# A change to a kernel

A Trainium2 kernel in raw Bass. Each change is traced through the code before it is run; then its result is given, and at the end why.

## The kernel

This version passes the check below. Parts that the changes do not touch are left out, as marked.

~~~python
from contextlib import ExitStack
import concourse.bass as bass
from concourse import mybir
from concourse.alu_op_type import AluOpType as ALU
ACT = mybir.ActivationFunctionType
AX = mybir.AxisListType
F32 = mybir.dt.float32
I32 = mybir.dt.int32
BF16 = mybir.dt.bfloat16
P = 128
C = 64
J = 4
F = J * C
TG = 8
GE = TG * P
SLOTS = 4
WINDOW = 80
EPS = 1e-5
WEIGHT_PARTS = (("w_lin", 2 * P), ("w_self", 2 * P), ("w_back", 2 * P), ("w_m1", P), ("w_m2", P), ("w_m3", P),
                ("w_m4", 2 * F), ("poly0", 5), ("poly1", 4), ("affine", 3))
WEIGHT_COLUMNS = sum(width for _name, width in WEIGHT_PARTS)
class Shapes:
    def __init__(self, nodes, edges):
# ... lines 24 to 26 left out
        self.half = self.pairs * P
        self.rows = 2 * self.half
        self.second = nodes - self.half
# ... lines 30 to 34 left out
def at_least(engine, semaphore, value):
    if isinstance(value, int) and value <= 0:
        return
    engine.wait_ge(semaphore, value)
def clear(engine, passed):
    engine.sem_inc(passed, 1)
def run_steps(engine, step, steps, extra):
    first = 2 * SLOTS
    last = steps - SLOTS
    for g in range(min(first, steps)):
        step(g // SLOTS, g % SLOTS)
    if last > first:
        with engine.Fori(first // SLOTS, last // SLOTS) as i:
            for u in range(SLOTS):
                step(i, u)
    for g in range(max(last, first), steps + extra):
        step(g // SLOTS, g % SLOTS)
def in_pairs(engine, step, count, begin=0):
    bodies = count // 2
    for n in range(begin, min(4, count)):
        step(n // 2, n % 2)
    if bodies > 3:
        with engine.Fori(2, bodies - 1) as i:
            for s in range(2):
                step(i, s)
    for n in range(max(4, 2 * (bodies - 1)), count):
        step(n // 2, n % 2)
def slot_of(i, u, ahead=0):
    return i + (u + ahead) // SLOTS, (u + ahead) % SLOTS
def build(nc, x_cm, src_idx, dst_pt, dst_rows, first_dst, sh_in, rbf_in, w_up_dram, table_dram, out, sizes):
    sz = sizes
    G = sz.groups
    with ExitStack() as top:
        def sem(name):
            return top.enter_context(nc.semaphore(name))
        def keep(name, shape, dt=F32):
            return top.enter_context(nc.sbuf_tensor(name, shape, dt))
        up_dram = nc.dram_tensor("up_rows", (sz.rows, F), F32, kind="Internal").ap()
        sums_dram = nc.dram_tensor("message_sums", (sz.sum_rows, F), F32, kind="Internal").ap()
        identity = keep("identity", [P, P])
        fold_halves = keep("fold_halves", [P, P])
        x = keep("x", [P, J, sz.half])
        w_up = keep("w_up", [P, 2, P])
        table = keep("table", [P, WEIGHT_COLUMNS])
        at = 0
        parts = {}
        for name, width in WEIGHT_PARTS:
            parts[name] = table[:, at:at + width]
            at += width
        w_m4 = parts["w_m4"]
        zeros = keep("zeros", [P, F])
        eps_col = keep("eps_col", [P, 1])
# ... lines 87 to 95 left out
        with ExitStack() as ctx:
            def sb(name, shape, dt=F32):
                return ctx.enter_context(nc.sbuf_tensor(name, shape, dt))
# ... lines 99 to 104 left out
            x_ring = [sb(f"x_ring{s}", [P, J, CH * P]) for s in range(2)]
            rows_f = sb("rows_f", [P, G])
            far = sb("far", [P, 4])
            up_sb = [sb(f"up_sb{s}", [P, CH, 2, J, C]) for s in range(2)]
            up_ps = [[ctx.enter_context(nc.psum_tensor(f"up_ps{s}_{q}", [P, J, 2, C], F32))
# ... lines 110 to 125 left out
            def _(sp):
                sp.dma_start(w_up[:, :, :].rearrange("p v c -> p (v c)"), w_up_dram).then_inc(w_up_in, 16)
                def load(i, s):
                    k = 2 * i + s
                    at_least(sp, up_done, CH * (k - 1))
                    at_least(sp, x_kept, k - 1)
                    sp.dma_start(x_ring[s][:, :, :],
                                 x_cm[:, :, bass.ds(k * (CH * P), CH * P)]).then_inc(x_in[s], 16)
                load(0, 0)
                load(0, 1)
                sp.dma_start(dst_i[:, :], dst_pt).then_inc(dst_in, 16)
                sp.dma_start(base_i[:, :], first_dst.to_broadcast([P, G])).then_inc(dst_in, 16)
                sp.dma_start(table[:, :], table_dram).then_inc(table_in, 16)
                in_pairs(sp, load, chunks, 2)
                for s in range(2):
                    sp.wait_ge(up_out[s], 32 * ((chunks + 1 - s) // 2))
            @block.gpsimd
            def _(pool):
                nc.gpsimd.memset(identity[:, :], 0.0).then_inc(patterns, 1)
# ... lines 145 to 148 left out
                nc.gpsimd.affine_select(out=identity[:, :], in_=identity[:, :], compare_op=ALU.not_equal,
# ... lines 150 to 155 left out
            def _(act):
                def project(i, s):
                    k = 2 * i + s
                    at_least(act, up_out[s], 32 * i)
# ... lines 160 to 164 left out
                    for h in range(2):
                        act.dma_start(
                            up_dram[bass.ds(k * (CH * P) + h * sz.half, CH * P), :]
# ... lines 168 to 170 left out
                in_pairs(act, project, chunks)
            @block.vector
            def _(dve):
                nc.vector.memset(zeros[:, :], 0.0)
                nc.vector.memset(ones[:, :], 1.0)
                nc.vector.memset(eps_col[:, :], EPS).then_inc(dve_step, 1)
                def keep_nodes(i, s):
                    k = 2 * i + s
                    dve.wait_ge(x_in[s], 16 * (i + 1))
                    nc.vector.tensor_copy(x[:, :, bass.ds(k * (CH * P), CH * P)],
                                          x_ring[s][:, :, :]).then_inc(x_kept, 1)
                def patterns_and_fold():
# ... lines 183 to 185 left out
                    for h in range(2):
                        cols = slice(h * C, (h + 1) * C)
                        nc.vector.tensor_tensor(fold_halves[:, cols], identity[:, 0:C], identity[:, C:P], ALU.add)
                def relative_destinations():
                    dve.wait_ge(dst_in, 32)
                    nc.vector.tensor_copy(base_f[:, :], base_i[:, :]).then_inc(dve_step, 1)
                    nc.vector.tensor_tensor(rel[:, :].rearrange("p (g t) -> p g t", t=TG),
                                            dst_i[:, :].rearrange("p (g t) -> p g t", t=TG),
                                            base_i[:, :].unsqueeze(2).to_broadcast([P, G, TG]), ALU.subtract)
# ... lines 195 to 199 left out
                def find_misfits():
                    nc.vector.tensor_reduce(far[:, 0:1], rel[:, :], AX.X, ALU.max)
                    nc.vector.tensor_reduce(far[:, 1:2], rel[:, :], AX.X, ALU.min).then_inc(dve_step, 1)
# ... lines 203 to 207 left out
                def scale_dot_weights():
                    dve.wait_ge(table_in, 16)
                    for h in range(2):
                        dots = w_m4[:, h * F + 2 * C:h * F + 3 * C]
                        nc.vector.tensor_scalar(dots, dots, float(3.0 ** -0.5), None, ALU.mult).then_inc(dve_step, 1)
# ... lines 213 to 218 left out
                in_pairs(dve, keep_nodes, chunks, len(stages))
# ... lines 220 to 224 left out
            def _(pe):
                pe.wait_ge(w_up_in, 16)
                def project(i, s):
                    k = 2 * i + s
                    pe.wait_ge(x_in[s], 16 * (i + 1))
                    at_least(pe, copied, CH * (k - 1))
                    for q in range(CH):
                        for j in range(J):
                            last = nc.tensor.matmul(up_ps[s][q][:, j, :, :],
                                                    x_ring[s][:, j, q * P:(q + 1) * P],
                                                    w_up[:, min(j, 1), :], start=True, stop=True)
                        last.then_inc(up_done, 1)
                in_pairs(pe, project, chunks)
                pe.wait_ge(far_made, 1)
                nc.tensor.matmul(count_ps[:, :], ones[:, :], far[:, 0:1], start=True, stop=True).then_inc(counted, 1)
        for general in (False, True):
            edges(nc, sz, general, up_dram, sums_dram, src_idx, dst_rows, sh_in, rbf_in,
                  parts, zeros, zeroed, lane_row, lane_col, lower, rel, base_f, window_rows, misfit)
        node_phase(nc, sz, x, sums_dram, out, identity, fold_halves, parts, eps_col)
def edges(nc, sz, general, up_dram, sums_dram, src_idx, dst_rows, sh_in, rbf_in,
          parts, zeros, zeroed, lane_row, lane_col, lower, rel, base_f, window_rows, misfit):
    G = sz.groups
# ... lines 247 to 254 left out
    w_m1, w_m2, w_m3, w_m4 = parts["w_m1"][0:32, :], parts["w_m2"], parts["w_m3"], parts["w_m4"]
    with ExitStack() as ctx:
        def sb(name, shape, dt=F32):
            return ctx.enter_context(nc.sbuf_tensor(tag + name, shape, dt))
        def ps(name, shape):
            return ctx.enter_context(nc.psum_tensor(tag + name, shape, F32))
        def sem(name):
            return ctx.enter_context(nc.semaphore(tag + name))
        idx = [sb(f"idx{s}", [P, TG], I32) for s in range(SLOTS)]
        sh = [sb(f"sh{s}", [P, TG, 4]) for s in range(SLOTS)]
        rbf = [sb(f"rbf{s}", [32, 4 * P]) for s in range(SLOTS)]
        X = [sb(f"X{s}", [P, TG, C + F]) for s in range(SLOTS)]
# ... lines 267 to 269 left out
        scaled = [sb(f"scaled{s}", [P, TG, 2, C]) for s in range(2)]
        dots = [sb(f"dots{s}", [P, TG, 3, C]) for s in range(2)]
        dot01 = sb("dot01", [P, TG, C])
        part = sb("part", [P, TG, 5, C])
        msg = [sb(f"msg{s}", [P, TG, J, C]) for s in range(2)]
        hot = [sb(f"hot{s}", [P, TG, window]) for s in range(2)]
        sums = [sb(f"sums{s}", [window, F]) for s in range(2)]
# ... lines 277 to 280 left out
            before = sb("before", [P, TG, P], BF16)
# ... lines 282 to 286 left out
        tpw_ps = [ps(f"tpw_ps{b}", [P, 2, J, C]) for b in range(4)]
        sum_ps = [ps(f"sum_ps{b}", [window, F]) for b in range(2)]
        loaded = [sem(f"loaded{s}") for s in range(SLOTS)]
        gathered = [sem(f"gathered{s}") for s in range(SLOTS)]
        mm1, mm2, mm3 = sem("mm1"), sem("mm2"), sem("mm3")
# ... lines 292 to 297 stand in the diff
        hot_done = sem("hot_done")
        cross_done = sem("cross_done")
        own_done = sem("own_done")
        msg_done = sem("msg_done")
# ... lines 302 to 309 left out
        n_in = 4 if general else 3
        def chosen(engine):
            count = engine.value_load(misfit[0:1, 0:1], min_val=0, max_val=P)
            return engine.If(count > 0 if general else count < 1)
        @block.sync
        def _(sp):
            def step(i, u):
                g = SLOTS * i + u
                static = isinstance(g, int)
                if not (static and g >= G):
                    load(g, i, u)
                if static and g < SLOTS:
                    per = sz.sum_rows // P
                    part = slice(g * per // SLOTS, (g + 1) * per // SLOTS)
                    sp.dma_start(sums_dram.rearrange("(p r) f -> p r f", p=P)[:, part, :],
                                 zeros[:, :].unsqueeze(1).to_broadcast([P, part.stop - part.start, F]),
                                 ).then_inc(zeroed, 16)
                if not general and not (static and not 0 <= g - rows_lag < G):
                    at_least(sp, scattered, 16 * (g - rows_lag - SLOTS + 1))
                    sp.dma_start(sums_at[u][:, :],
                                 window_rows[0:window, bass.ds(g - rows_lag, 1)]).then_inc(rows_in[u], 16)
            def load(g, i, u):
                at_least(sp, msg_done, g - SLOTS + 1)
                sp.dma_start(idx[u][:, :], src_idx[bass.ds(g * P, P), :]).then_inc(loaded[u], 16)
                sp.dma_start(rbf[u][:, :], rbf_in[bass.ds(g * 32, 32), :]).then_inc(loaded[u], 16)
                sp.dma_start(sh[u][:, :, :].rearrange("p t k -> p (t k)"),
                             sh_in[bass.ds(g * P, P), :]).then_inc(loaded[u], 16)
                if general:
                    sp.dma_start(drow_i[u][:, :],
                                 dst_rows[bass.ds(g, 1), :].to_broadcast([P, GE])).then_inc(loaded[u], 16)
            with chosen(sp):
                run_steps(sp, step, G, 0 if general else rows_lag)
                sp.wait_ge(scattered, 16 * G * per_group)
        @block.gpsimd
        def _(pool):
            def step(i, u):
                g = SLOTS * i + u
                static = isinstance(g, int)
                if not (static and g >= G):
                    pool.wait_ge(loaded[u], 16 * n_in * (i + 1))
                    at_least(pool, msg_done, g - SLOTS + 1)
                    clear(pool, gathers_cleared)
                    for t in range(TG):
                        pool.indirect_dma_start(
                            out=X[u][:, t, C:C + F], out_offset=None, in_=up_dram[:, :],
                            in_offset=bass.IndirectOffsetOnAxis(ap=idx[u][:, t:t + 1], axis=0),
                        ).then_inc(gathered[u], 16)
                done = g - scatter_lag
                if static and not 0 <= done < G:
                    return
                before_i, before_u = slot_of(i, u, -scatter_lag)
                for t in range(per_group):
                    n = done * per_group + t
                    s = t % 2 if general else before_u % 2
                    at = sums_at[s if general else before_u]
# ... lines 365 to 367 left out
                    if static and n == 0:
                        pool.wait_ge(zeroed, 16 * SLOTS)
                    at_least(pool, scattered, 16 * n)
                    clear(pool, scatters_cleared)
                    pool.indirect_dma_start(
                        out=sums_dram[:, :],
                        out_offset=bass.IndirectOffsetOnAxis(ap=at[:, 0:1], axis=0),
                        in_=sums[s][:, :], in_offset=None, compute_op=ALU.add,
                    ).then_inc(scattered, 16)
            with chosen(pool):
                run_steps(pool, step, G, scatter_lag)
        @block.tensor
        def _(pe):
            def layer1(i, u):
                g = SLOTS * i + u
                pe.wait_ge(loaded[u], 16 * n_in * (i + 1))
                at_least(pe, act2, g)
# ... lines 385 to 394 left out
            def layer4(g, u, q):
                if q == 0:
                    pe.wait_ge(act3, g + 1)
                at_least(pe, part_done, 4 * g - 4 + q + 1)
                nc.tensor.matmul(tpw_ps[q][:, :, :, :], hid3[u % 2][:, q * P:(q + 1) * P],
                                 w_m4[:, :], start=True, stop=True).then_inc(mm4, 1)
            def reduce_group(g, u):
                pe.wait_ge(hot_done, g + 1)
                pe.wait_ge(msg_done, g + 1)
                if not general:
                    at_least(pe, sums_out, g - 1)
                for t in range(TG):
                    n = g * TG + t
                    if general:
                        at_least(pe, sums_out, 2 * (n - 1))
# ... lines 410 to 417 left out
            def step(i, u):
                g = SLOTS * i + u
                static = isinstance(g, int)
                ni, nu = slot_of(i, u, 1)
                ahead = not (static and g + 1 >= G)
                here = not (static and g >= G)
                if ahead:
# ... lines 425 to 428 left out
                if ahead:
# ... lines 430 to 433 left out
                if ahead:
                    layer3(ni, nu)
                if not (static and g < reduce_lag):
                    reduce_group(g - reduce_lag, (u - reduce_lag) % SLOTS)
            with chosen(pe):
# ... lines 439 to 441 left out
                run_steps(pe, step, G, reduce_lag)
        @block.scalar
        def _(act):
# ... lines 445 to 451 left out
            def scale_weights(g, u, q):
                if q == 0:
                    at_least(act, own_done, 2 * (g - 1))
                act.wait_ge(mm4, 4 * g + q + 1)
                for h in range(2):
                    t = q + 4 * h
                    done = nc.scalar.activation(scaled[u % 2][:, t, :, :], tpw_ps[q][:, h, 0:2, :],
                                                ACT.Copy, scale=sh[u][:, t, 0:1])
                done.then_inc(scaled_done, 1)
            def dot_products(i, u, tiles):
                g = SLOTS * i + u
                if tiles[0] == 0:
                    act.wait_ge(loaded[u], 16 * n_in * (i + 1))
                    act.wait_ge(gathered[u], 16 * TG * (i + 1))
                    at_least(act, u_done, g - 1)
                for t in tiles:
                    for k in range(3):
                        done = nc.scalar.activation(dots[u % 2][:, t, k, :],
                                                    X[u][:, t, (2 + k) * C:(3 + k) * C],
                                                    ACT.Copy, scale=sh[u][:, t, k + 1:k + 2])
                if tiles[-1] == TG - 1:
                    done.then_inc(dots_done, 1)
            def copy_sums(g, u):
                for t in range(per_group):
# ... lines 476 to 478 left out
                    at_least(act, scattered, 16 * (n - 1))
# ... lines 480 to 482 left out
            def step(i, u):
                g = SLOTS * i + u
                static = isinstance(g, int)
                ni, nu = slot_of(i, u, 1)
                ahead = not (static and g + 1 >= G)
                here = not (static and g >= G)
                if static and g < 2:
# ... lines 490 to 496 left out
                    dot_products(ni, nu, range(TG))
                    return
                if ahead:
                    silu(0, ni, nu)
                    dot_products(ni, nu, (0,))
# ... lines 502 to 504 left out
                if ahead:
                    dot_products(ni, nu, (1,))
# ... lines 507 to 509 left out
                if ahead:
                    dot_products(ni, nu, (2,))
                if here:
                    scale_weights(g, u, 3)
                if ahead:
                    silu(2, ni, nu)
                    dot_products(ni, nu, range(3, TG))
                if not (static and not 0 <= g - copy_lag < G):
                    copy_sums(g - copy_lag, (u - copy_lag) % SLOTS)
            with chosen(act):
# ... lines 520 to 526 stand in the diff
            def make_hot(g, i, u):
                if general:
                    dve.wait_ge(loaded[u], 16 * n_in * (i + 1))
                at_least(dve, summed, per_group * (g - 1))
                here = rel[:, bass.ds(g * TG, TG)].unsqueeze(2).to_broadcast([P, TG, window])
                if general:
                    nc.vector.tensor_tensor(drow_f[:, :, :], drow_i[u][:, :].rearrange("p (t e) -> p t e", t=TG),
                                            base_f[:, bass.ds(g, 1)].unsqueeze(2).to_broadcast([P, TG, P]),
# ... lines 535 to 537 left out
                else:
                    lanes = lane_row[:, 0:window].unsqueeze(1).to_broadcast([P, TG, window])
                nc.vector.tensor_tensor(hot[u % 2][:, :, :], lanes, here, ALU.is_equal).then_inc(hot_done, 1)
            def rank(g, u):
                at_least(dve, sums_out, 2 * TG * (g - 1))
                dve.wait_ge(hot_done, g + 1)
                nc.vector.tensor_tensor(before[:, :, :], hot[u % 2][:, :, :],
                                        lower[:, :].unsqueeze(1).to_broadcast([P, TG, P]), ALU.mult)
                nc.vector.tensor_tensor(dst[:, :], rel[:, bass.ds(g * TG, TG)],
                                        base_f[:, bass.ds(g, 1)].to_broadcast([P, TG]),
                                        ALU.add).then_inc(rank_step, 1)
                dve.wait_ge(rank_step, 4 * g + 2)
                nc.vector.tensor_reduce(earlier[:, :], before[:, :, :], AX.X, ALU.max)
                nc.vector.tensor_scalar(spare[:, :], dst[:, :], -1.0,
                                        float(sz.dump), ALU.mult, ALU.add).then_inc(rank_step, 1)
                dve.wait_ge(rank_step, 4 * g + 3)
                nc.vector.tensor_scalar(earlier[:, :], earlier[:, :], 0.0, None, ALU.is_gt)
                nc.vector.tensor_scalar(spare[:, :], spare[:, :], lane_col[:, 0:1], None,
                                        ALU.add).then_inc(rank_step, 1)
                dve.wait_ge(rank_step, 4 * g + 4)
                nc.vector.tensor_tensor(spare[:, :], spare[:, :], earlier[:, :], ALU.mult).then_inc(cross_done, 1)
# ... lines 559 to 565 stand in the diff
                dve.wait_ge(dot01_done, g + 1)
                nc.vector.tensor_tensor(X[u][:, :, 0:C], dot01[:, :, :], dots[u % 2][:, :, 2, :],
                                        ALU.add).then_inc(u_done, 1)
            def step(i, u):
                g = SLOTS * i + u
                static = isinstance(g, int)
                if static and g >= G:
                    return
                ahead = not (static and g + 1 >= G)
                nu = (u + 1) % SLOTS
                crosses = 2 * g + 2 if general else g + 1
                x = X[u]
                dve.wait_ge(u_done, g + 1)
                at_least(dve, msg_done, g)
                for q in range(4):
                    dve.wait_ge(scaled_done, 4 * g + q + 1)
                    nc.vector.tensor_tensor(
                        part[:, q::4, 0::4, :], tpw_ps[q][:, :, 2:4, :],
                        x[:, q::4, 0:2 * C].rearrange("p t (b c) -> p t b c", b=2), ALU.mult,
# ... lines 585 to 588 left out
                at_least(dve, summed, per_group * (g - 1))
                nc.vector.tensor_tensor(msg[u % 2][:, :, 0, :], scaled[u % 2][:, :, 0, :],
                                        x[:, :, C:2 * C], ALU.mult).then_inc(own_done, 1)
                nc.vector.tensor_tensor(msg[u % 2][:, :, 1:4, :],
                                        scaled[u % 2][:, :, 1:2, :].to_broadcast([P, TG, 3, C]),
                                        x[:, :, 2 * C:5 * C].rearrange("p t (k c) -> p t k c", k=3),
                                        ALU.mult).then_inc(own_done, 1)
                dve.wait_ge(part_done, 4 * g + 4)
                nc.vector.tensor_tensor(part[:, :, 1:4, :], part[:, :, 4:5, :].to_broadcast([P, TG, 3, C]),
                                        sh[u][:, :, 1:4].unsqueeze(3).to_broadcast([P, TG, 3, C]),
                                        ALU.mult).then_inc(cross_done, 1)
                if ahead:
# ... lines 601 to 603 left out
                nc.vector.tensor_tensor(msg[u % 2][:, :, :, :], msg[u % 2][:, :, :, :],
                                        part[:, :, 0:4, :], ALU.add).then_inc(msg_done, 1)
                if ahead:
                    sum_last(g + 1, nu)
# ... lines 608 to 618 stand in the diff
    with ExitStack() as ctx:
        def sb(name, shape, dt=F32):
            return ctx.enter_context(nc.sbuf_tensor("node_" + name, shape, dt))
        def ps(name, shape):
            return ctx.enter_context(nc.psum_tensor("node_" + name, shape, F32))
        def sem(name):
            return ctx.enter_context(nc.semaphore("node_" + name))
        o = sb("o", [P, J, sz.half])
        squares = sb("squares", [P, 3, sz.half])
        rows = [sb(f"rows{s}", [P, J, 2, C]) for s in range(2)]
        msg_t = [sb(f"msg_t{s}", [P, J, P]) for s in range(2)]
        a = [sb(f"a{s}", [P, J, P]) for s in range(2)]
        a_sq = [sb(f"a_sq{s}", [P, 3, P]) for s in range(2)]
        b = [sb(f"b{s}", [P, J, P]) for s in range(2)]
# ... lines 633 to 638 stand in the diff
        o_ps = [ps(f"o_ps{s}", [P, J, P]) for s in range(2)]
        stat_ps = ps("stat_ps", [P, 6])
        total = sb("total", [P, 6])
        mean = sb("mean", [P, 2])
        power = sb("power", [P, 2])
# ... lines 644 to 656 stand in the diff
        sq_done, vv_done, acc1_done = sem("sq_done"), sem("vv_done"), sem("acc1_done")
        poly_step, b_done = sem("poly_step"), sem("b_done")
        o0_step = sem("o0_step")
        o_done, o_out = sem("o_done"), sem("o_out")
# ... lines 661 to 664 left out
        z_done, z_turned = sem("z_done"), sem("z_turned")
        bn_step, mv_done, sd_done = sem("bn_step"), sem("mv_done"), sem("sd_done")
        rs_done, nb_done = sem("rs_done"), sem("nb_done")
        moments_cleared = sem("moments_cleared")
        y_done = sem("y_done")
        y_out = [sem(f"y_out{s}") for s in range(2)]
        def features(row, bank, h):
            cols = slice(h * C, (h + 1) * C)
            return ((row[:, 0:C], bank[:, 0, cols]),
                    (row[:, C:F].rearrange("p (c k) -> p k c", k=3), bank[:, 1:4, cols]))
        block = ctx.enter_context(nc.Block())
        @block.sync
        def _(sp):
            def load(i, s):
                n = 2 * i + s
                at_least(sp, turned, n - 1)
                for h in range(2):
                    sp.dma_start(rows[s][:, :, h, :],
                                 sums_dram[bass.ds(n * P + h * sz.half, P), :].rearrange("p (j c) -> p j c", j=J)).then_inc(rows_in[s], 16)
            load(0, 0)
            load(0, 1)
            for n in (2, 3):
                load(n // 2, n % 2)
            with sp.Fori(2, N // 2) as i:
# ... lines 689 to 704 stand in the diff
                pool.wait_ge(sq_done, n + 1)
                at_least(pool, b_done, 2 * (n - 1))
                nc.gpsimd.tensor_tensor(vv[s][:, :], a_sq[s][:, 0, :], a_sq[s][:, 1, :], ALU.add).then_inc(vv_done, 1)
                pool.wait_ge(vv_done, 2 * n + 1)
# ... lines 709 to 722 stand in the diff
            def turn(i, s):
                n = 2 * i + s
                pe.wait_ge(rows_in[s], 32 * (i + 1))
                at_least(pe, turned_out, n - 1)
                for j in range(J):
                    last = nc.tensor.transpose(tr_ps[s][:, j, :], rows[s][:, j, :, :], identity[:, :])
                last.then_inc(turned, 1)
            def linear(n, s):
                pe.wait_ge(turned_out, n + 1)
                at_least(pe, a_out, 2 * (n - 1))
                nc.tensor.matmul(a_ps[s][:, 0, :], w_lin[:, 0, :], msg_t[s][:, 0, :], start=True, stop=True)
                nc.tensor.matmul(a_ps[s][:, 1:4, :], w_lin[:, 1, :], msg_t[s][:, 1:4, :],
                                 start=True, stop=True).then_inc(a_done, 1)
            def back(n, s):
                at_least(pe, o_out, n - 1)
                here = x[:, :, bass.ds(n * P, P)]
                nc.tensor.matmul(o_ps[s][:, 0, :], w_self[:, 0, :], here[:, 0, :], start=True, stop=False)
                pe.wait_ge(b_done, 2 * n + 2)
                nc.tensor.matmul(o_ps[s][:, 0, :], w_back[:, 0, :], b[s][:, 0, :], start=False, stop=True)
                nc.tensor.matmul(o_ps[s][:, 1:4, :], w_self[:, 1, :], here[:, 1:4, :], start=True, stop=False)
                nc.tensor.matmul(o_ps[s][:, 1:4, :], w_back[:, 1, :], b[s][:, 1:4, :],
                                 start=False, stop=True).then_inc(o_done, 1)
            def forward(i, s):
# ... lines 746 to 758 stand in the diff
            pe.wait_ge(squares_done, 4)
            pe.wait_ge(third_done, 2)
# ... lines 761 to 773 stand in the diff
                act.wait_ge(turned, n + 1)
                at_least(act, a_done, n - 1)
                nc.scalar.activation(msg_t[s][:, :, :], tr_ps[s][:, :, :], ACT.Copy).then_inc(turned_out, 1)
            def a_copy(n, s):
                act.wait_ge(a_done, n + 1)
                at_least(act, b_done, 2 * (n - 1))
                nc.scalar.activation(a_sq[s][:, :, :], a_ps[s][:, 1:4, :], ACT.Square).then_inc(sq_done, 1)
                nc.scalar.activation(acc1[s][:, :], a_ps[s][:, 0, :], ACT.Identity, bias=poly1[:, 1:2],
                                     scale=poly1[:, 2:3]).then_inc(a_out, 1)
                nc.scalar.activation(a[s][:, :, :], a_ps[s][:, :, :], ACT.Copy).then_inc(a_out, 1)
            def forward(i, s):
# ... lines 785 to 798 stand in the diff
                                 accum_out=total[:, 3:4]).then_inc(squares_done, 1)
            act.wait_ge(mean_done, 1)
            nc.scalar.activation(squares[:, 0, 0:sz.second], o[:, 0, 0:sz.second], ACT.Square,
                                 bias=mean[:, 1:2], accum_out=total[:, 1:2]).then_inc(squares_done, 1)
            rest = slice(sz.second, sz.half)
            nc.scalar.activation(squares[0:C, 0, rest], o[0:C, 0, rest], ACT.Square,
                                 bias=mean[0:C, 1:2], accum_out=total[0:C, 2:3]).then_inc(squares_done, 1)
            act.wait_ge(squares_done, 1)
            nc.scalar.activation(squares[:, 1, :], o[:, 2, :], ACT.Square,
                                 accum_out=total[:, 4:5]).then_inc(squares_done, 1)
# ... lines 809 to 825 stand in the diff
                n = 2 * i + s
                a0 = a[s][:, 0, :]
                acc0_s, acc1_s, vv_s = acc0[s][:, :], acc1[s][:, :], vv[s][:, :]
                dve.wait_ge(a_out, 2 * n + 2)
                nc.vector.tensor_scalar(acc0_s, a0, poly0[:, 3:4], poly0[:, 1:2], ALU.mult, ALU.add).then_inc(poly_step, 1)
                nc.vector.tensor_tensor(acc1_s, acc1_s, a0, ALU.mult).then_inc(poly_step, 1)
                dve.wait_ge(poly_step, 5 * n + 1)
                nc.vector.tensor_tensor(acc0_s, acc0_s, a0, ALU.mult).then_inc(poly_step, 1)
                dve.wait_ge(poly_step, 5 * n + 2)
                dve.wait_ge(vv_done, 2 * n + 2)
                nc.vector.scalar_tensor_tensor(out=acc1_s, in0=vv_s, scalar=poly1[:, 3:4], in1=acc1_s,
                                               op0=ALU.mult, op1=ALU.add).then_inc(acc1_done, 1)
                dve.wait_ge(poly_step, 5 * n + 3)
                nc.vector.scalar_tensor_tensor(out=acc0_s, in0=vv_s, scalar=poly0[:, 4:5], in1=acc0_s,
                                               op0=ALU.mult, op1=ALU.add).then_inc(poly_step, 1)
                dve.wait_ge(acc1_done, n + 1)
                at_least(dve, o_done, n - 1)
                nc.vector.scalar_tensor_tensor(out=b[s][:, 1:4, :],
                                               in0=acc1_s.unsqueeze(1).to_broadcast([P, 3, P]),
                                               scalar=poly1[:, 0:1], in1=a[s][:, 1:4, :],
                                               op0=ALU.add, op1=ALU.mult).then_inc(b_done, 1)
                dve.wait_ge(poly_step, 5 * n + 4)
                nc.vector.scalar_tensor_tensor(out=acc0_s, in0=acc0_s, scalar=poly0[:, 0:1], in1=a0,
                                               op0=ALU.add, op1=ALU.mult).then_inc(poly_step, 1)
                dve.wait_ge(poly_step, 5 * n + 5)
                nc.vector.scalar_tensor_tensor(out=b[s][:, 0, :], in0=vv_s, scalar=poly0[:, 2:3], in1=acc0_s,
                                               op0=ALU.mult, op1=ALU.add).then_inc(b_done, 1)
            in_pairs(dve, contract, N)
            nodes = float(sz.nodes)
            nc.vector.memset(total[C:P, 2:3], 0.0).then_inc(third_done, 1)
            dve.wait_ge(o0_step, N + 1)
            nc.vector.tensor_reduce(total[:, 0:1], o0_sum[:, :], AX.X, ALU.add).then_inc(total0, 1)
            dve.wait_ge(folded, 1)
            nc.vector.tensor_scalar(mean[:, 0:1], stat_ps[:, 0:1], 1.0 / nodes, None, ALU.mult)
            nc.vector.tensor_scalar(mean[:, 1:2], stat_ps[:, 0:1], -1.0 / nodes, None, ALU.mult).then_inc(mean_done, 1)
            dve.wait_ge(o_out, N)
            nc.vector.scalar_tensor_tensor(out=squares[:, 2, :], in0=o[:, 3, :], scalar=1.0, in1=o[:, 3, :],
                                           op0=ALU.mult, op1=ALU.mult,
                                           accum_out=total[:, 5:6]).then_inc(third_done, 1)
            dve.wait_ge(folded, 2)
            nc.vector.tensor_reduce(power[:, 0:1], stat_ps[:, 1:3], AX.X, ALU.add)
            nc.vector.tensor_reduce(power[:, 1:2], stat_ps[:, 3:6], AX.X, ALU.add).then_inc(stat_step, 1)
            dve.wait_ge(stat_step, 1)
            nc.vector.tensor_scalar(power[:, 0:1], power[:, 0:1], 1.0 / nodes, None, ALU.mult).then_inc(power_done, 1)
            nc.vector.tensor_scalar(power[:, 1:2], power[:, 1:2], 1.0 / (3 * nodes), None, ALU.mult).then_inc(power_done, 1)
            dve.wait_ge(root_done, 1)
            nc.vector.reciprocal(gain[:, 0:2], root[:, :]).then_inc(gain_step, 1)
            dve.wait_ge(gain_step, 1)
            nc.vector.tensor_tensor(gain[:, 2:3], gain[:, 0:1], affine[:, 0:1], ALU.mult)
            nc.vector.tensor_tensor(gain[:, 3:4], gain[:, 1:2], affine[:, 2:3], ALU.mult).then_inc(gain_step, 1)
            dve.wait_ge(gain_step, 2)
            nc.vector.tensor_tensor(shift[:, 0:1], mean[:, 1:2], gain[:, 2:3], ALU.mult).then_inc(gain_step, 1)
            dve.wait_ge(gain_step, 3)
            nc.vector.tensor_tensor(shift[:, 1:2], shift[:, 0:1], affine[:, 1:2], ALU.add).then_inc(gain_step, 1)
# ... lines 880 to 918 stand in the diff
        both = np.zeros((2 * m.shape[0], 2 * m.shape[1]), m.dtype)
        both[:m.shape[0], :m.shape[1]] = m
        both[m.shape[0]:, m.shape[1]:] = m
        return both
    def scalar_vector(name):
        return np.concatenate([two_blocks(w[name + "0"]), two_blocks(w[name + "1"])], axis=1)
    m4 = np.concatenate([w["M4"][:, part * C:(part + 1) * C] for part in (0, 2, 3, 1)], axis=1)
    affine = np.stack([w["gamma0"], w["beta0"], w["gamma1"]], axis=1)
    parts = {
# ... lines 928 to 932 left out
    return scalar_vector("W_up"), np.concatenate([parts[name] for name, _width in WEIGHT_PARTS], axis=1)
def kernel(x, src, dst, edge_attr_16, edge_attr_4, **layer):
# ... lines 935 to 937 left out
    x, src, dst, rbf, sh = (np.asarray(v) for v in (x, src, dst, edge_attr_16, edge_attr_4))
    sz = Shapes(x.shape[0], src.shape[0])
    more = sz.padded_edges - sz.edges
    xp = np.pad(x, ((0, sz.rows - sz.nodes), (0, 0)))
    comps = np.concatenate([xp[:, None, :C], xp[:, C:].reshape(sz.rows, C, 3).transpose(0, 2, 1)], axis=1)
    x_cm = comps.reshape(2, sz.half, J, C).transpose(0, 3, 2, 1).reshape(P, J, sz.half)
    src_p = np.pad(src, (0, more), mode="edge").reshape(sz.groups, TG, P)
    dst_p = np.pad(dst, (0, more), mode="edge").reshape(sz.groups, TG, P)
    sh_p = np.pad(sh, ((0, more), (0, 0))).reshape(sz.groups, TG, P, 4)
# ... lines 947 to 962 left out
    out = nc.dram_tensor("out_dram", (sz.rows, F), F32, kind="ExternalOutput").ap()
# ... lines 964 to 967 left out
~~~

## The check

Each version is built for the chip and then run in the instruction-level simulator with its race detector on. The run must end, and the outputs must be finite and agree with the reference within bounds. A version can fail by a data race, a semaphore race, a deadlock, NaN or inf, wrong values, a read of memory that it has not written, or a refusal by the build. The simulator fills memory that was never written with NaN and refuses most reads of bytes that still belong to an earlier tile. The race detector takes semaphore waits and drains, with what follows from them, as order. Queue order serves between TensorE's matmuls and transposes, except in the row-tile case below; on another engine it does not order a compute instruction's write after an earlier compute instruction's read, whatever the distance. It also counts as data races, when nothing orders them, two engines on one PSUM bank and 32-partition quadrant, reads included; two matmuls from different row tiles of one tiling mode into one bank and quadrant; and two Pool instructions in which different Q7 cores both read or both write the same 16 partitions, the cores being counted from each operand's start partition. A wait on an engine's compute instruction covers its earlier compute instructions. Most reads of SBUF or PSUM bytes last written under another tensor's name are refused, padding included.

## Change 1, to the kernel above

~~~diff
--- before.py
+++ after.py
@@ -292,6 +292,7 @@
         act1, act2, act3 = sem("act1"), sem("act2"), sem("act3")
         mm4 = sem("mm4")
         scaled_done = sem("scaled_done")
+        first_dots_done = sem("first_dots_done")
         dots_done = sem("dots_done")
         dot01_done, u_done = sem("dot01_done"), sem("u_done")
         part_done = sem("part_done")
@@ -520,7 +521,6 @@
                 silu(0, 0, 0)
                 silu(1, 0, 0)
                 silu(2, 0, 0)
-                dot_products(0, 0, range(TG))
                 run_steps(act, step, G, copy_lag)
         @block.vector
         def _(dve):
@@ -559,7 +559,10 @@
                 dve.wait_ge(cross_done, 2 * g + 1)
                 nc.vector.tensor_tensor(rows_i[u % 2][:, :], spare[:, :], dst[:, :], ALU.add)
             def sum_first(g, u):
-                dve.wait_ge(dots_done, g + 1)
+                if isinstance(g, int) and g == 0:
+                    dve.wait_ge(first_dots_done, 1)
+                else:
+                    dve.wait_ge(dots_done, g)
                 nc.vector.tensor_tensor(dot01[:, :, :], dots[u % 2][:, :, 0, :], dots[u % 2][:, :, 1, :],
                                         ALU.add).then_inc(dot01_done, 1)
             def sum_last(g, u):
@@ -608,11 +611,18 @@
                 if not general:
                     make_hot(g, i, u)
             with chosen(dve):
+                dve.wait_ge(loaded[0], 16 * n_in)
+                dve.wait_ge(gathered[0], 16 * TG)
+                nc.vector.tensor_tensor(dots[0][:, :, :, :],
+                                        X[0][:, :, 2 * C:5 * C].rearrange("p t (k c) -> p t k c", k=3),
+                                        sh[0][:, :, 1:4].unsqueeze(3).to_broadcast([P, TG, 3, C]),
+                                        ALU.mult).then_inc(first_dots_done, 1)
                 sum_first(0, 0)
                 sum_last(0, 0)
                 run_steps(dve, step, G, 0)
 def node_phase(nc, sz, x, sums_dram, out, identity, fold_halves, parts, eps_col):
     N = sz.pairs
+    Q = 2
     w_lin, w_self, w_back = (parts[name].rearrange("p (v c) -> p v c", v=2)
                              for name in ("w_lin", "w_self", "w_back"))
     poly0, poly1, affine = parts["poly0"], parts["poly1"], parts["affine"]
@@ -633,6 +643,7 @@
         vv = [sb(f"vv{s}", [P, P]) for s in range(2)]
         acc0 = [sb(f"acc0{s}", [P, P]) for s in range(2)]
         acc1 = [sb(f"acc1{s}", [P, P]) for s in range(2)]
+        unused = sb("unused", [P, 1])
         o0_sum = sb("o0_sum", [P, P])
         tr_ps = [ps(f"tr_ps{s}", [P, J, P]) for s in range(2)]
         a_ps = [ps(f"a_ps{s}", [P, J, P]) for s in range(2)]
@@ -644,13 +655,14 @@
         root = sb("root", [P, 2])
         gain = sb("gain", [P, 4])
         shift = sb("shift", [P, 2])
-        z = [sb(f"z{s}", [P, J, P]) for s in range(2)]
-        bn = [sb(f"bn{s}", [P, 2, 6]) for s in range(2)]
-        mv = [sb(f"mv{s}", [P, 2, 2]) for s in range(2)]
-        sd = [sb(f"sd{s}", [P, 2]) for s in range(2)]
-        rs = [sb(f"rs{s}", [P, 2]) for s in range(2)]
-        nb = [sb(f"nb{s}", [P, 2]) for s in range(2)]
-        y = [sb(f"y{s}", [P, 2, F]) for s in range(2)]
+        z = [sb(f"z{s}", [P, J, Q * P]) for s in range(2)]
+        bn = [sb(f"bn{s}", [P, Q, 2, 6]) for s in range(2)]
+        mv = [sb(f"mv{s}", [P, Q, 2, 2]) for s in range(2)]
+        sd = [sb(f"sd{s}", [P, Q, 2]) for s in range(2)]
+        rs = [sb(f"rs{s}", [P, Q, 2]) for s in range(2)]
+        nb = [sb(f"nb{s}", [P, Q, 2]) for s in range(2)]
+        y = [sb(f"y{s}", [P, Q, 2, F]) for s in range(2)]
+        z_ps = [[tr_ps[s], o_ps[s]] for s in range(2)]
         rows_in = [sem(f"rows_in{s}") for s in range(2)]
         turned, turned_out = sem("turned"), sem("turned_out")
         a_done, a_out = sem("a_done"), sem("a_out")
@@ -689,16 +701,14 @@
                 for s in range(2):
                     load(i, s)
             def store(i, s):
-                n = 2 * i + s
-                sp.wait_ge(y_done, n + 1)
+                m = 2 * i + s
+                sp.wait_ge(y_done, Q * (m + 1))
                 for h in range(2):
-                    sp.dma_start(out[bass.ds(n * P + h * sz.half, P), :],
-                                 y[s][:, h, :]).then_inc(y_out[s], 16)
-            with sp.Fori(0, N // 2) as i:
-                for s in range(2):
-                    store(i, s)
+                    sp.dma_start(out[bass.ds(m * (Q * P) + h * sz.half, Q * P), :].rearrange("(q p) f -> p q f", p=P),
+                                 y[s][:, :, h, :]).then_inc(y_out[s], 16)
+            in_pairs(sp, store, N // Q)
             for s in range(2):
-                sp.wait_ge(y_out[s], 32 * (N // 2))
+                sp.wait_ge(y_out[s], 32 * ((N // Q + 1 - s) // 2))
         @block.gpsimd
         def _(pool):
             def squared_length(n, s):
@@ -709,14 +719,15 @@
                 nc.gpsimd.tensor_tensor(vv[s][:, :], vv[s][:, :], a_sq[s][:, 2, :], ALU.add).then_inc(vv_done, 1)
             def forward(i, s):
                 n = 2 * i + s
-                if not (isinstance(n, int) and n + 1 >= N):
-                    squared_length(n + 1, 1 - s)
+                if not (isinstance(n, int) and n + 2 >= N):
+                    squared_length(n + 2, s)
                 pool.wait_ge(o_out, n + 1)
                 pool.wait_ge(o0_step, n + 1)
                 nc.gpsimd.tensor_tensor(o0_sum[:, :], o0_sum[:, :], o[:, 0, bass.ds(n * P, P)],
                                         ALU.add).then_inc(o0_step, 1)
             nc.gpsimd.memset(o0_sum[:, :], 0.0).then_inc(o0_step, 1)
             squared_length(0, 0)
+            squared_length(1, 1)
             in_pairs(pool, forward, N)
         @block.tensor
         def _(pe):
@@ -746,13 +757,15 @@
                 n = 2 * i + s
                 static = isinstance(n, int)
                 if not (static and n + 2 >= N):
-                    turn(i + 1, s)
-                if not (static and n + 1 >= N):
-                    linear(n + 1, 1 - s)
+                    linear(n + 2, s)
+                if not (static and n + 3 >= N):
+                    turn(i + 1 + s, 1 - s)
                 back(n, s)
             turn(0, 0)
             turn(0, 1)
             linear(0, 0)
+            turn(1, 0)
+            linear(1, 1)
             in_pairs(pe, forward, N)
             pe.wait_ge(total0, 1)
             nc.tensor.matmul(stat_ps[:, 0:1], fold_halves[:, :], total[:, 0:1], start=True, stop=True).then_inc(folded, 1)
@@ -761,13 +774,15 @@
             pe.wait_ge(mean_done, 1)
             nc.tensor.matmul(stat_ps[:, 1:6], fold_halves[:, :], total[:, 1:6], start=True, stop=True).then_inc(folded, 1)
             def turn_back(i, s):
-                n = 2 * i + s
-                pe.wait_ge(z_done, 2 * n + 2)
-                at_least(pe, y_done, n - 1)
-                for j in range(J):
-                    last = nc.tensor.transpose(tr_ps[s][:, j, :], z[s][:, j, :], identity[:, :])
-                last.then_inc(z_turned, 1)
-            in_pairs(pe, turn_back, N)
+                m = 2 * i + s
+                pe.wait_ge(z_done, 2 * m + 2)
+                for q in range(Q):
+                    at_least(pe, y_done, Q * (m - 2) + q + 1)
+                    for j in range(J):
+                        last = nc.tensor.transpose(z_ps[s][q][:, j, :], z[s][:, j, q * P:(q + 1) * P],
+                                                   identity[:, :])
+                    last.then_inc(z_turned, 1)
+            in_pairs(pe, turn_back, N // Q)
         @block.scalar
         def _(act):
             def turn_copy(n, s):
@@ -785,14 +800,17 @@
                 n = 2 * i + s
                 static = isinstance(n, int)
                 if not (static and n + 2 >= N):
-                    turn_copy(n + 2, s)
-                if not (static and n + 1 >= N):
-                    a_copy(n + 1, 1 - s)
+                    a_copy(n + 2, s)
+                if not (static and n + 3 >= N):
+                    turn_copy(n + 3, 1 - s)
                 act.wait_ge(o_done, n + 1)
                 nc.scalar.activation(o[:, :, bass.ds(n * P, P)], o_ps[s][:, :, :], ACT.Copy).then_inc(o_out, 1)
+            nc.scalar.activation(unused[:, :], eps_col[:, 0:1], ACT.Sqrt)
             turn_copy(0, 0)
             turn_copy(1, 1)
             a_copy(0, 0)
+            turn_copy(2, 0)
+            a_copy(1, 1)
             in_pairs(act, forward, N)
             act.wait_ge(o_out, N)
             nc.scalar.activation(squares[:, 1, :], o[:, 1, :], ACT.Square,
@@ -809,17 +827,18 @@
             act.wait_ge(power_done, 2)
             nc.scalar.activation(root[:, :], power[:, :], ACT.Sqrt, bias=eps_col[:, 0:1]).then_inc(root_done, 1)
             def finish(i, s):
-                n = 2 * i + s
-                act.wait_ge(mv_done, 2 * n + 2)
-                nc.scalar.activation(sd[s][:, :], mv[s][:, :, 1], ACT.Sqrt, bias=eps_col[:, 0:1]).then_inc(sd_done, 1)
-                act.wait_ge(nb_done, n + 1)
+                m = 2 * i + s
+                act.wait_ge(mv_done, 2 * Q * (m + 1))
+                nc.scalar.activation(sd[s][:, :, :], mv[s][:, :, :, 1], ACT.Sqrt, bias=eps_col[:, 0:1]).then_inc(sd_done, 1)
+                act.wait_ge(nb_done, m + 1)
                 at_least(act, y_out[s], 32 * i)
-                for h in range(2):
-                    for to, frm in features(y[s][:, h, :], tr_ps[s], h):
-                        last = nc.scalar.activation(to, frm, ACT.Identity, bias=nb[s][:, h:h + 1],
-                                                    scale=rs[s][:, h:h + 1])
-                last.then_inc(y_done, 1)
-            in_pairs(act, finish, N)
+                for q in range(Q):
+                    for h in range(2):
+                        for to, frm in features(y[s][:, q, h, :], z_ps[s][q], h):
+                            last = nc.scalar.activation(to, frm, ACT.Identity, bias=nb[s][:, q, h:h + 1],
+                                                        scale=rs[s][:, q, h:h + 1])
+                    last.then_inc(y_done, 1)
+            in_pairs(act, finish, N // Q)
         @block.vector
         def _(dve):
             def contract(i, s):
@@ -880,39 +899,44 @@
             dve.wait_ge(gain_step, 4)
             nc.vector.tensor_scalar(x[:, 0, :], x[:, 0, :], shift[:, 1:2], None, ALU.add).then_inc(gain_step, 1)
             dve.wait_ge(gain_step, 5)
-            def residual(n, s):
-                at_least(dve, z_turned, n - 1)
-                at = bass.ds(n * P, P)
-                for j, k, g in ((0, 1, 2), (1, 4, 3)):
+            def residual(m, s, parts):
+                at_least(dve, z_turned, Q * (m - 1))
+                at = bass.ds(m * (Q * P), Q * P)
+                for j, k, g in parts:
                     nc.vector.scalar_tensor_tensor(out=z[s][:, j:k, :], in0=o[:, j:k, at], scalar=gain[:, g:g + 1],
                                                    in1=x[:, j:k, at], op0=ALU.mult, op1=ALU.add).then_inc(z_done, 1)
-            def moments(n, s):
-                dve.wait_ge(z_turned, n + 1)
-                at_least(dve, sd_done, n - 1)
-                for h in range(2):
-                    nc.vector.bn_stats(bn[s][:, h, :], tr_ps[s][:, :, h * C:(h + 1) * C]).then_inc(bn_step, 1)
-                for h in range(2):
-                    dve.wait_ge(bn_step, 2 * n + h + 1)
-                    clear(dve, moments_cleared)
-                    nc.vector.bn_aggr(mv[s][:, h, :], bn[s][:, h, :]).then_inc(mv_done, 1)
-            def finish(n, s):
-                dve.wait_ge(sd_done, n + 1)
-                at_least(dve, y_done, n - 1)
-                nc.vector.reciprocal(rs[s][:, :], sd[s][:, :]).then_inc(rs_done, 1)
-                dve.wait_ge(rs_done, n + 1)
-                nc.vector.scalar_tensor_tensor(out=nb[s][:, :], in0=mv[s][:, :, 0], scalar=-1.0, in1=rs[s][:, :],
-                                               op0=ALU.mult, op1=ALU.mult).then_inc(nb_done, 1)
+            scalar_part, vector_part = (0, 1, 2), (1, 4, 3)
+            def moments(m, s):
+                at_least(dve, sd_done, m - 1)
+                for q in range(Q):
+                    dve.wait_ge(z_turned, Q * m + q + 1)
+                    for h in range(2):
+                        nc.vector.bn_stats(bn[s][:, q, h, :],
+                                           z_ps[s][q][:, :, h * C:(h + 1) * C]).then_inc(bn_step, 1)
+                for q in range(Q):
+                    for h in range(2):
+                        dve.wait_ge(bn_step, 2 * Q * m + 2 * q + h + 1)
+                        clear(dve, moments_cleared)
+                        nc.vector.bn_aggr(mv[s][:, q, h, :], bn[s][:, q, h, :]).then_inc(mv_done, 1)
+            def finish(m, s):
+                dve.wait_ge(sd_done, m + 1)
+                at_least(dve, y_done, Q * (m - 1))
+                nc.vector.reciprocal(rs[s][:, :, :], sd[s][:, :, :]).then_inc(rs_done, 1)
+                dve.wait_ge(rs_done, m + 1)
+                nc.vector.scalar_tensor_tensor(out=nb[s][:, :, :], in0=mv[s][:, :, :, 0], scalar=-1.0,
+                                               in1=rs[s][:, :, :], op0=ALU.mult, op1=ALU.mult).then_inc(nb_done, 1)
             def step(i, s):
-                n = 2 * i + s
-                static = isinstance(n, int)
-                residual(n, s)
-                if not (static and n < 1):
-                    moments(n - 1, 1 - s)
-                    finish(n - 1, 1 - s)
-            in_pairs(dve, step, N)
-            dve.wait_ge(z_turned, N)
-            moments(N - 1, 1)
-            finish(N - 1, 1)
+                m = 2 * i + s
+                ahead = not (isinstance(m, int) and m + 2 >= N // Q)
+                moments(m, s)
+                if ahead:
+                    residual(m + 2, s, [scalar_part])
+                finish(m, s)
+                if ahead:
+                    residual(m + 2, s, [vector_part])
+            residual(0, 0, [scalar_part, vector_part])
+            residual(1, 1, [scalar_part, vector_part])
+            in_pairs(dve, step, N // Q)
 def lay_out_weights(w):
     import numpy as np
     def two_blocks(m):
~~~

### Trace

1. The diff, hunk by hunk.
 - New semaphore `first_dots_done`. ACT loses `dot_products(0, 0, range(TG))`. `sum_first` waits on the new semaphore for group 0 and on `dots_done >= g` otherwise. DVE gains a product into `dots[0]` from `X[0]` and `sh[0]`.
 - `Q = 2`, and a tile `unused` [P, 1].
 - `z`, `bn`, `mv`, `sd`, `rs`, `nb` and `y` gain a factor Q. `z_ps` aliases `tr_ps` and `o_ps`.
 - `store` works on m = groups of Q pairs, through `in_pairs`.
 - Pool: `squared_length` runs two ahead instead of one.
 - PE: `linear` runs two ahead, `turn` three ahead, with a new prologue. `turn_back` works per m.
 - ACT: `a_copy` two ahead, `turn_copy` three ahead, an early Sqrt, `finish` per m.
 - DVE: `residual`, `moments`, `finish` and `step` per m, with residuals 0 and 1 issued first.

2. Group 0's dots. DVE waits `loaded[0] >= 16*n_in` and `gathered[0] >= 128`, then writes `dots[0]` whole: [P, 8, 3, 64] from `X[0][:, :, 2*C:5*C]` and a broadcast `sh[0]`. Both inputs are SBUF and start at partition 0. Could group 4's loads or gathers meet these waits? They need `at_least(..., msg_done, g - SLOTS + 1)` = 1, which DVE raises later in its own order. `sum_first(0, 0)` follows `first_dots_done`. ACT's first increment of `dots_done` is now for group 1, and `sum_first` of group 1 waits for 1; group 5 waits for 5, which is the fifth increment. The count agrees.

3. Who next writes `dots[0]`? ACT for group 2, behind `at_least(act, u_done, g - 1)` = 1. `u_done` 1 comes from `sum_last(0, 0)`, which is after the DVE product and both reads. Does ACT now lack a wait for `sh[0]` in `scale_weights(0, ...)`? `act.wait_ge(mm4, ...)` follows PE's wait on `loaded[0]` in `layer1`, so the load is ordered through PE. This part closes.

4. The node prologue. PE issues turn 0, turn 1, linear 0, turn 2 (`turn(1, 0)`), linear 1. ACT issues turn_copy 0, turn_copy 1, a_copy 0, turn_copy 2, a_copy 1. Turn 2 needs `turned_out >= 1`, linear 1 needs 2, turn_copy 2 needs `turned >= 3` and `a_done >= 1`, a_copy 1 needs `a_done >= 2`. All are met in the order given.

5. First trips of `forward`. n = 0: PE does linear 2 (`turned_out >= 3`, `a_out >= 2`), turn 3 through `turn(i + 1 + s, 1 - s)` = turn(1, 1), then back 0 (`b_done >= 2`). ACT does a_copy 2 (`a_done >= 3`, `b_done >= 2`), turn_copy 3 (`turned >= 4`), then the o copy. Pool does squared_length 2 (`sq_done >= 3`, `b_done >= 2`). Contract 0 has `a_out` 2 and `vv_done` 2 from the prologue, so `b_done` 2 arrives. n = 1: linear 3 needs `turned_out` 4 and `a_out` 4, then turn(2, 0) = turn 4. No cycle appears here.

6. The end of the loop needs care, because the skips are written `not (static and ...)` and hold only for Python integers. `in_pairs(engine, step, count)` has `bodies = count // 2`, a head n = 0..3, then `with engine.Fori(2, bodies - 1) as i`, then a tail from `2 * (bodies - 1)`. The tail's start shows that the Fori end is exclusive. The last i is bodies - 2.
 N is even: the passing code ended with `moments(N - 1, 1)`, slot 1 for pair N - 1, and stored and loaded through loops to `N // 2`. So bodies = N/2, and the last trips of the loop have n = N - 4 and n = N - 3.

7. Put N = 20: bodies = 10, Fori(2, 9), last i = 8, n = 16 and 17, tail 18 and 19.
 - Before the change the deepest reach was n + 2 = 19, within N.
 - After it, at i = 8, s = 1, `n + 3` is 20 = N. Inside the loop n is not an int, so `static` is False and `if not (static and n + 3 >= N)` is true. PE runs `turn(i + 1 + s, 1 - s)` = turn(10, 0), which is pair 20. No such pair exists.

8. What does that turn wait for? `pe.wait_ge(rows_in[s], 32 * (i + 1))` with s = 0 and i = 10 asks `rows_in[0] >= 352`. SP loads `load(0, 0)`, `load(0, 1)`, n = 2, 3, then `sp.Fori(2, N // 2)` with i = 2..9. Slot 0 is loaded 10 times at two DMAs of 16 each, so `rows_in[0]` ends at 320. Nothing else in the printed lines raises it. PE stands there for ever, before `back` of pair 17.

9. Is there a way round it? ACT at the same n does `turn_copy(n + 3, 1 - s)` with `act.wait_ge(turned, n + 1)`, here 21. PE makes only 20 turns before the blocked one, so ACT stands too. DVE's later contract waits `o_done` and `a_out`, and Pool's `forward` waits `o_out`; neither gives SP another load. For any even N of 10 or more the figures are the same: a wait for 32*(N/2 + 1) against 32*(N/2). N of 6 or less escapes, since `bodies > 3` then fails and every trip is static. The sizes are left out; a loop-built kernel with groups of 1024 edges and a window of 80 rows suggests many more pairs.

10. The two-ahead parts at the same place: `linear(n + 2)`, `a_copy(n + 2)` and `squared_length(n + 2)` reach N - 1 at most in the loop. These are in range, so only the three-ahead calls overrun.

11. The final phase, briefly. With K = N // 2 and `in_pairs(..., K)`, `residual(m + 2)` inside the loop reaches K - 1 for even K and K - 2 for odd K. `z[s]` is rewritten after `z_turned >= Q*(m - 1)`, which is both turns of m - 2. `turn_back` waits `y_done >= Q*(m - 2) + q + 1` for each aliased bank, and `moments` waits `z_turned >= Q*m + q + 1`. The wait for stores, `32 * ((N // Q + 1 - s) // 2)`, matches the number per slot. `o_ps` is free by then: `turn_back` follows `z_done`, which follows the statistics over all of `o`. No fault is found here.

12. Space: `z` and `y` grow by about 8 KiB per partition. Node counts are left out, so no total can be formed. `unused` is only written.

13. Weighing: the overrun in step 8 holds on every schedule once the loop has more than one trip, and the wait stops PE before any out-of-range transpose runs. No earlier race was found in the edge phase. The forecast is a hang in the node phase, PE on `rows_in[0]` and ACT on `turned`. The remaining doubt is an N small enough to leave no loop.

Verdict before the run: it deadlocks (chance of passing: 8 in 100).

### Result

The version deadlocked.

~~~text
DeadlockException: Deadlock detected!
simulate(): machine quiescent with 17 timeline(s) still parked — deadlock:
  core 0 I-7864: parked on SemWait { wait: SyncWait { sync_type: semaphore, id: 216, ant_name: Some("node_y_done"), wait_mode: sem_ge_imm, wait_value: Some(2), wait_reg: None }, receive_overhead_ns: 0 }
  core 0 I-8021: parked on SemWait { wait: SyncWait { sync_type: semaphore, id: 198, ant_name: Some("node_o_out"), wait_mode: sem_ge_reg, wait_value: None, wait_reg: Some("Pool_tmp_7992") }, receive_overhead_ns: 8 }
  core 0 I-8473: parked on SemWait { wait: SyncWait { sync_type: semaphore, id: 187, ant_name: Some("node_turned"), wait_mode: sem_ge_reg, wait_value: None, wait_reg: Some("Activation_tmp_8470") }, receive_overhead_ns: 4 }
  core 0 I-8801: parked on SemWait { wait: SyncWait { sync_type: semaphore, id: 197, ant_name: Some("node_o_done"), wait_mode: sem_ge_imm, wait_value: Some(24), wait_reg: None }, receive_overhead_ns: 7 }
[cut]
~~~

## Trying a fix

Steps 7 to 9 found this. ACT is parked on `node_turned` in `turn_copy(n + 3, 1 - s)`. The `node_o_done` wait for 24 is DVE's `n - 1` at n = 25, so N is 26. The message is cut before PE's line. Both three-ahead loops must end one body earlier.

~~~diff
--- before.py
+++ after.py
@@ -50,13 +50,13 @@
     for g in range(max(last, first), steps + extra):
         step(g // SLOTS, g % SLOTS)
-def in_pairs(engine, step, count, begin=0):
+def in_pairs(engine, step, count, begin=0, tail=1):
     bodies = count // 2
     for n in range(begin, min(4, count)):
         step(n // 2, n % 2)
-    if bodies > 3:
-        with engine.Fori(2, bodies - 1) as i:
+    if bodies > 2 + tail:
+        with engine.Fori(2, bodies - tail) as i:
             for s in range(2):
                 step(i, s)
-    for n in range(max(4, 2 * (bodies - 1)), count):
+    for n in range(max(4, 2 * (bodies - tail)), count):
         step(n // 2, n % 2)
 def slot_of(i, u, ahead=0):
@@ -767,5 +767,5 @@
             turn(1, 0)
             linear(1, 1)
-            in_pairs(pe, forward, N)
+            in_pairs(pe, forward, N, tail=2)
             pe.wait_ge(total0, 1)
             nc.tensor.matmul(stat_ps[:, 0:1], fold_halves[:, :], total[:, 0:1], start=True, stop=True).then_inc(folded, 1)
@@ -812,5 +812,5 @@
             turn_copy(2, 0)
             a_copy(1, 1)
-            in_pairs(act, forward, N)
+            in_pairs(act, forward, N, tail=2)
             act.wait_ge(o_out, N)
             nc.scalar.activation(squares[:, 1, :], o[:, 1, :], ACT.Square,
~~~

With N = 26 the PE and ACT loops end at n = 21 and reach pair 24. Pairs 22 to 25 are static, so `n + 3 >= N` skips the missing pair 26, and every other caller keeps its bounds. The final phase, with 13 groups, runs for the first time; its counts and the reuse of `z_ps` agree on paper. A race or wrong value hidden there is the remaining risk. Chance of passing: 88 in 100.

The patched version passed the check.

The pass confirms that PE and ACT no longer ask for pair N, and that the final phase runs cleanly at this size; the patched version was not run on a chip. The patch cures the fault and keeps every lookahead and overlap. It gives up one looped body on each of the two engines, unrolled instead. "must end one body earlier" is too strong: a shorter lookahead would also serve. No other printed loop overruns.

## Why change 1 failed

A wait above everything that its semaphore can receive never ends. The rule comes from the code, and a chip would hang too. A guard that tests for a Python integer does not act inside `engine.Fori` where the loop value is not a Python integer, so there the loop's end and the lookahead together have to keep every index that looks ahead in range, unless a test at run time does. Before the change the deepest reach in the loop was n + 2 = N - 1, which the old end allowed.

The trace in hindsight. Steps 6 to 9 decided it, with N = 20 as a stand-in. The result settles the open doubt of step 13: N is large enough to leave a loop. The message also agrees with step 9's account of ACT, Pool and DVE. The last sentence of step 9, that there are many more pairs, was a guess about sizes that are left out; step 12 formed no total for the same reason. Step 3 took from left-out lines that `layer1` of group 0 precedes its `mm4`. The pass of the patched version agrees with step 10 for `squared_length(n + 2)`, whose loop kept its end; the loops of PE and ACT now end one body earlier, so it does not test `linear(n + 2)` and `a_copy(n + 2)` at the old end. It also agrees with step 11, that the final phase has no fault, at the one size that ran.

To carry over. When a software pipeline is made to look further ahead, recompute the deepest index at the last trip of the runtime loop, because a bounds guard that tests for a Python integer does not act where the loop value is not one.
